# A change to a kernel

A Trainium2 kernel in Tile. Each change is traced through the code before it is run; then its result is given, and at the end why.

## The inputs

From the reference program:

~~~python
kernel_name = 'mk_hybrid_d1_jaxref_r4_9c7f5c'
~~~

The reference program's inputs, by name, type and shape:

~~~text
L0_attn_a_x: float32 [2, 1024, 512]
L0_attn_a_Wq: float32 [512, 512]
L0_attn_a_bq: float32 [512]
L0_attn_a_Wk: float32 [512, 512]
L0_attn_a_bk: float32 [512]
L0_attn_a_Wv: float32 [512, 512]
L0_attn_a_bv: float32 [512]
L0_attn_a_Wbeta: float32 [512, 4]
L0_attn_a_bbeta: float32 [4]
L0_attn_a_Walpha: float32 [512, 4]
L0_attn_a_balpha: float32 [4]
L0_attn_b_W_q: float32 [512, 512]
L0_attn_b_W_k: float32 [512, 512]
L0_attn_b_W_v: float32 [512, 512]
L0_attn_b_W_o: float32 [512, 512]
L0_ffn_wq_gate: int32 [1408, 512]
L0_ffn_s_gate: float32 [1408]
L0_ffn_wq_up: int32 [1408, 512]
L0_ffn_s_up: float32 [1408]
L0_ffn_wq_down: int32 [512, 1408]
L0_ffn_s_down: float32 [512]
~~~

## The kernel

This version passes the check below. Lines that stand in the diff are not repeated here, as marked.

~~~python
# ... lines 1 to 5 stand in the diff
from concourse.masks import make_identity
from concourse._compat import with_exitstack
F32 = mybir.dt.float32
F32R = mybir.dt.float32r
I32 = mybir.dt.int32
AF = mybir.ActivationFunctionType
ALU = mybir.AluOpType
AX = mybir.AxisListType
P = 128
D = 512
KD = D // P
T = 1024
NB = 2
NT = NB * T // P
H = 4
HID = 1408
KH = HID // P
ST = 4
NST = NT // ST
# ... lines 25 to 37 stand in the diff
    pp = ctx.enter_context(tc.tile_pool(name="psum", bufs=8, space=bass.MemoryType.PSUM))
    def psum(name):
        return pp.tile([P, 512], F32, tag="ps", name=name)
    ident = cp.tile([P, P], F32, name="ident")
    make_identity(nc, ident)
    ones = cp.tile([P, P], F32, name="ones")
    nc.gpsimd.memset(ones, 1.0)
    le = cp.tile([P, P], F32, name="le")
    nc.gpsimd.affine_select(
        out=le, in_=ones, compare_op=ALU.is_ge, fill=0.0, base=0, pattern=[[1, P]], channel_multiplier=-1
# ... lines 48 to 66 stand in the diff
        nc.tensor.matmul(ps, lhs_lo, rhs_hi, start=False, stop=last)
    def new_xT(name):
# ... lines 69 to 76 stand in the diff
        mv = mp.tile([P, 2], F32, tag="mv", name=f"mv_{name}")
        nc.vector.bn_aggr(mv, bn)
        ve = mp.tile([P, 1], F32, tag="ve", name=f"ve_{name}")
        nc.vector.tensor_scalar(ve, mv[:, 1:2], EPS, None, ALU.add)
        rs = mp.tile([P, 1], F32, tag="rs", name=f"rs_{name}")
# ... lines 82 to 169 stand in the diff
            zb, za = z[:, :, 0:4], z[:, :, 4:8]
            e = sm([2, ST, 4], "e")
            nc.vector.scalar_tensor_tensor(e[:, 0], zb, -1.0, zb, ALU.mult, ALU.max)
            nc.vector.tensor_scalar(e[:, 1], za, -87.0, None, ALU.max)
            nc.scalar.activation(e, e, AF.Exp, scale=-1.0)
            u = sm([2, ST, 4], "u")
            nc.vector.tensor_scalar(u, e, 1.0, None, ALU.add)
            r = sm([2, ST, 4], "r")
            nc.vector.reciprocal(r, u)
            la = sm([ST, 4], "la")
            nc.vector.tensor_scalar(la, r[:, 1], 1e-6, None, ALU.add)
            nc.scalar.activation(la, la, AF.Ln)
            lu = sm([ST, 4], "lu")
            nc.scalar.activation(lu, u[:, 0], AF.Ln)
            c = sm([ST, 4], "c")
            nc.vector.scalar_tensor_tensor(c, u[:, 0], 1.0, e[:, 0], ALU.subtract, ALU.subtract)
            nc.vector.tensor_tensor(c, c, r[:, 0], ALU.mult)
# ... lines 187 to 207 stand in the diff
                mm3(
                    ps,
                    w[:, h * P : (h + 1) * P],
                    w[:, 512 + h * P : 512 + (h + 1) * P],
                    xh[:, k, :],
                    xl[:, k, :],
                    k == 0,
# ... lines 215 to 244 stand in the diff
                ps = psum(f"p{nm}{t}")
# ... lines 246 to 257 stand in the diff
            s1 = mp.tile([P, H], F32, tag="s1", name=f"s1{t}")
# ... lines 259 to 265 stand in the diff
                nc.vector.tensor_tensor(s2, s1, ec[:, 1, i, :], ALU.mult)
                kw = tl("kw", t)
                nc.gpsimd.tensor_tensor(kw, kf, s2.unsqueeze(2).to_broadcast([P, H, P]), ALU.mult)
            kva[t] = kb, kw, v
        def scores(t):
            st, i = divmod(t, ST)
            kb, kw, v = kva[t]
            pkT = psum(f"pkT{t}").rearrange("p (h c) -> p h c", h=H)
# ... lines 274 to 280 stand in the diff
                for h in range(H):
                    nc.tensor.matmul(pd[:, h, :], kw[:, h, :], v[:, h, :], start=True, stop=True)
                new = tl("state", t, pool=a3)
                if t % NC == 0:
                    nc.vector.tensor_copy(new, pd)
                else:
                    old = tl("sdec", t)
                    nc.gpsimd.tensor_tensor(
                        old, sta[t], ec[:, 2, i, :].unsqueeze(2).to_broadcast([P, H, P]), ALU.mult
                    )
                    nc.vector.tensor_tensor(new, pd, old, ALU.add)
                sta[t + 1] = new
            if t > 0:
                chunk_out(t - 1)
            pS = psum(f"pS{t}").rearrange("p (h c) -> p h c", h=H)
            for h in range(H):
                nc.tensor.matmul(pS[:, h, :], kT[:, h, :], qTa[st][:, h, bass.ts(i, P)], start=True, stop=True)
            at = tl("at", t)
            nc.vector.tensor_tensor(at, pS, deca[t], ALU.mult)
            ata[t] = at
        def chunk_out(t):
            st, i = divmod(t, ST)
            v = kva[t][2]
            ec = sca[st][1]
            xr = xp.tile([P, D], F32, tag="xres", name=f"xra{t}")
            nc.sync.dma_start(out=xr, in_=x_in[t * P : (t + 1) * P, :])
            xr3 = xr.rearrange("p (h c) -> p h c", h=H)
            pl = psum(f"pl{t}").rearrange("p (h c) -> p h c", h=H)
            for h in range(H):
                nc.tensor.matmul(pl[:, h, :], ata[t][:, h, :], v[:, h, :], start=True, stop=True)
            nc.vector.tensor_tensor(xr3, pl, xr3, ALU.add)
            if t % NC > 0:
                pg = psum(f"pg{t}").rearrange("p (h c) -> p h c", h=H)
                for h in range(H):
                    nc.tensor.matmul(
                        pg[:, h, :], qTa[st][:, h, bass.ts(i, P)], sta[t][:, h, :], start=True, stop=True
                    )
                for h in range(H):
                    nc.vector.scalar_tensor_tensor(
# ... lines 320 to 382 stand in the diff
                    for s in range(2):
                        ps = psum(f"pgu{nm}{st}_{j}_{s}")
                        for k in range(KD):
                            w = wgu[j][:, s * 512 + k * P : s * 512 + (k + 1) * P]
                            nc.tensor.matmul(ps, w, xh[:, k, :], start=k == 0, stop=False)
                            nc.tensor.matmul(ps, w, xl[:, k, :], start=False, stop=k == KD - 1)
                        pgu.append(ps)
                    sg = fp.tile([P, 512], F32, tag="sg", name=f"sg{nm}{st}_{j}")
                    nc.scalar.activation(sg, pgu[0], AF.Silu, scale=sg_s[:, j : j + 1])
                    hh = f1.tile([P, 512], F32R, tag="hh", name=f"hh{nm}{st}_{j}")
                    hl = f1.tile([P, 512], F32R, tag="hl", name=f"hl{nm}{st}_{j}")
# ... lines 394 to 425 stand in the diff
            xh, xl = xT
            qh = b1.tile([P, KD, 512], F32R, tag="qh", name=f"qh{name}")
            ql = b1.tile([P, KD, 512], F32R, tag="ql", name=f"ql{name}")
            for m in range(KD):
                ps = psum(f"pqb{name}_{m}")
                for k in range(KD):
                    mm3(
                        ps,
                        wm[k][:, m * P : (m + 1) * P],
                        wm[k][:, 512 + m * P : 512 + (m + 1) * P],
                        xh[:, k, :],
                        xl[:, k, :],
                        k == 0,
                        k == KD - 1,
                    )
                split(qh[:, m, :], ql[:, m, :], ps)
            return qh, ql
        def scores_b(b, i):
            t = b * NK + i
            qh, ql = qTs[b, i // ST]
            cs = bass.ts(i % ST, P)
            pS = []
            mx = mp.tile([P, 2], F32, tag="mx", name=f"mx{t}")
            for s in range(2):
                xh, xl = xTs[b, s]
                ps = psum(f"psc{t}_{s}")
                for k in range(KD):
                    mm3(ps, qh[:, k, cs], ql[:, k, cs], xh[:, k, :], xl[:, k, :], k == 0, k == KD - 1)
                nc.vector.tensor_reduce(mx[:, s : s + 1], ps, AX.X, ALU.max)
                pS.append(ps)
            nm = mp.tile([P, 1], F32, tag="nm", name=f"nm{t}")
            nc.vector.tensor_tensor(nm, mx[:, 0:1], mx[:, 1:2], ALU.max)
            nc.vector.tensor_scalar(nm, nm, -SC, None, ALU.mult)
            pe = bp.tile([P, T], F32, tag="pe", name=f"pe{t}")
            rs = mp.tile([P, 2], F32, tag="rsum", name=f"rsum{t}")
            for s in range(2):
                nc.scalar.activation(
                    pe[:, s * 512 : (s + 1) * 512],
                    pS[s],
                    AF.Exp,
                    bias=nm,
                    scale=SC,
                    accum_out=rs[:, s : s + 1],
                )
            ri = mp.tile([P, 1], F32, tag="ri", name=f"ri{t}")
            nc.vector.tensor_tensor(ri, rs[:, 0:1], rs[:, 1:2], ALU.add)
            nc.vector.reciprocal(ri, ri)
            pes[t] = pe, ri
        def probs_T(b, i):
            t = b * NK + i
            pe, ri = pes[t]
            pts = []
            for s in range(2):
                ps = psum(f"ppt{t}_{s}").rearrange("p (k c) -> p k c", k=4)
                for k in range(4):
                    nc.tensor.transpose(ps[:, k, :], pe[:, (s * 4 + k) * P : (s * 4 + k + 1) * P], ident)
                th = bp.tile([P, 4, P], F32R, tag=f"pth{s}", name=f"pth{t}_{s}")
                tlo = bp.tile([P, 4, P], F32R, tag=f"ptl{s}", name=f"ptl{t}_{s}")
                split(th, tlo, ps)
                pts.append((th, tlo))
            ptT[t] = pts, ri
        def out_b(b, i):
            t = b * NK + i
            pts, ri = ptT[t]
            xr = xp.tile([P, D], F32, tag="xres", name=f"xrb{t}")
            nc.sync.dma_start(out=xr, in_=x2[t])
            po = psum(f"pob{t}")
            for k in range(NK):
                th, tlo = pts[k // 4]
                mm3(po, th[:, k % 4, :], tlo[:, k % 4, :], vs[b, k][0], vs[b, k][1], k == 0, k == NK - 1)
            nc.vector.scalar_tensor_tensor(xr, po, ri, xr, ALU.mult, ALU.add)
            nc.sync.dma_start(out=x3[t], in_=xr)
        def v_tile(b, kt):
            xh, xl = xTs[b, kt // ST]
            cs = bass.ts(kt % ST, P)
            ps = psum(f"pvb{b}_{kt}")
            for k in range(KD):
                w = wvo[k]
                mm3(ps, xh[:, k, cs], xl[:, k, cs], w[:, 0:512], w[:, 512:1024], k == 0, k == KD - 1)
            h_ = b1.tile([P, 512], F32R, tag=f"vh{kt}", name=f"vh{b}_{kt}")
            l_ = b1.tile([P, 512], F32R, tag=f"vl{kt}", name=f"vl{b}_{kt}")
# ... lines 507 to 527 stand in the diff
            for i in range(NK):
                if i + 1 < NK:
# ... lines 530 to 543 stand in the diff
    c = np.ascontiguousarray
    n = {k: np.asarray(v) for k, v in i.items()}
    def hid_cols(w):
        return w.T.reshape(KD, P, KH, P).transpose(2, 1, 0, 3)
    return {
        "x": c(n[A + "x"].reshape(NB * T, D)),
        "Wq": c(n[A + "Wq"]),
# ... lines 551 to 560 stand in the diff
        "Wo": c(n[B + "W_o"]),
        "wgu": c(
# ... lines 563 to 571 stand in the diff
    import concourse.tile as _tile
    from concourse import mybir as _mybir
    from concourse.bass_utils import run_bass_kernel_spmd as _run
    nc = _bacc.Bacc("TRN2", target_bir_lowering=False, num_devices=1)
    arrays, args = {}, {}
    for name, v in _layouts(inputs).items():
        arrays[f"in_{name}"] = v
        args[name] = nc.dram_tensor(
            f"in_{name}", v.shape, _mybir.dt.from_np(v.dtype), kind="ExternalInput"
        ).ap()
    o = nc.dram_tensor("out_0", (NB * T, D), F32, kind="ExternalOutput").ap()
    with _tile.TileContext(nc, schedule_with_timeline_sim=True) as tc:
        hybrid_block_kernel(tc, args, o)
    r = _run(nc, [arrays], core_ids=[0])
    return r.results[0]["out_0"].reshape(NB, T, D)
~~~

## The check

Each version is built for the chip and then run in the instruction-level simulator with its race detector on. The run must end, and the outputs must be finite and agree with the reference within bounds. A version can fail by a data race, a semaphore race, a deadlock, NaN or inf, wrong values, a read of memory that it has not written, or a refusal by the build. The simulator fills memory that was never written with NaN and refuses most reads of bytes that still belong to an earlier tile. Tile gives a tile its slot at its first write; tiles of one tag take their slots in the order in which the code first writes them, while other ready work may be reordered; a deadlock over slots is found when the kernel is built.

## Change 1, to the kernel above

~~~diff
--- before.py
+++ after.py
@@ -1,5 +1,5 @@
 import math
-from contextlib import ExitStack
+from contextlib import ExitStack, nullcontext
 import concourse.bass as bass
 import concourse.tile as tile
 from concourse import mybir
@@ -25,13 +25,15 @@
 NC = T // P
 EPS = 1e-5
 ZERO_POINT = 128.0
+WARM = 8
 @with_exitstack
 def hybrid_block_kernel(ctx: ExitStack, tc: tile.TileContext, a, out):
     nc = tc.nc
     cp = ctx.enter_context(tc.tile_pool(name="const", bufs=1))
     wp = ctx.enter_context(tc.tile_pool(name="weights", bufs=12))
-    sp = ctx.enter_context(tc.tile_pool(name="stage", bufs=2))
+    sp = ctx.enter_context(tc.tile_pool(name="stage", bufs=4))
     xp = ctx.enter_context(tc.tile_pool(name="x", bufs=2))
+    yp = ctx.enter_context(tc.tile_pool(name="y", bufs=1))
     tp = ctx.enter_context(tc.tile_pool(name="xT", bufs=3))
     mp = ctx.enter_context(tc.tile_pool(name="small", bufs=4))
     dp = ctx.enter_context(tc.tile_pool(name="dram", bufs=1, space=bass.MemoryType.DRAM))
@@ -48,19 +50,27 @@
     )
     gt = cp.tile([P, P], F32, name="gt")
     nc.vector.tensor_tensor(gt, ones, le, ALU.subtract)
-    gt_r = cp.tile([P, P], F32R, name="gt_r")
-    nc.vector.tensor_copy(gt_r, gt)
+    fold_f = cp.tile([48, 8], F32, name="fold_f")
+    nc.vector.tensor_reduce(
+        fold_f, ident[0:48, 0:64].rearrange("p (a b c) -> p c a b", a=2, b=4)[:, :, :, 0:2], AX.XY, ALU.add
+    )
+    fold = cp.tile([48, 8], F32R, name="fold")
+    nc.vector.tensor_copy(fold, fold_f)
     mhalf = cp.tile([P, 1], F32, name="mhalf")
     nc.gpsimd.memset(mhalf, -0.5)
-    def split(hi, lo, src):
+    def split(hi, lo, src, eng=None):
         nc.scalar.copy(hi, src)
-        nc.vector.tensor_tensor(lo, src, hi.bitcast(F32), ALU.subtract)
-    def load_split(tag, src_ap, name):
-        stg = sp.tile([P, 1024], F32, tag="stg", name=f"stg_{name}")
-        nc.sync.dma_start(out=stg[:, 0:512], in_=src_ap)
+        (eng or nc.vector).tensor_tensor(lo, src, hi.bitcast(F32), ALU.subtract)
+    def load_split(tag, src_ap, name, eng=None):
+        stg = sp.tile([P, 512], F32, tag="stg", name=f"stg_{name}")
+        nc.sync.dma_start(out=stg, in_=src_ap)
         w = wp.tile([P, 1024], F32R, tag=tag, name=name)
-        split(w[:, 0:512], w[:, 512:1024], stg[:, 0:512])
+        split(w[:, 0:512], w[:, 512:1024], stg, eng)
         return w
+    def load_codes(dst, src_ap, name):
+        stg = sp.tile([P, 512], I32, tag="stg", name=f"stg_{name}")
+        nc.sync.dma_start(out=stg, in_=src_ap)
+        nc.gpsimd.tensor_scalar(dst, stg, -ZERO_POINT, 1.0, ALU.add, ALU.mult)
     def mm3(ps, lhs_hi, lhs_lo, rhs_hi, rhs_lo, first, last):
         nc.tensor.matmul(ps, lhs_hi, rhs_hi, start=first, stop=False)
         nc.tensor.matmul(ps, lhs_hi, rhs_lo, start=False, stop=False)
@@ -69,8 +79,8 @@
         xh = tp.tile([P, KD, 512], F32R, tag="xh", name=f"xh_{name}")
         xl = tp.tile([P, KD, 512], F32R, tag="xl", name=f"xl_{name}")
         return xh, xl
-    def layernorm_T(src, xT, i, name):
-        xin = xp.tile([P, D], F32, tag="xin", name=f"xin_{name}")
+    def layernorm(src, name, tag="xin"):
+        xin = xp.tile([P, D], F32, tag=tag, name=f"xin_{name}")
         nc.sync.dma_start(out=xin, in_=src)
         bn = mp.tile([P, 6], F32, tag="bn", name=f"bn_{name}")
         nc.vector.bn_stats(bn, xin)
@@ -82,88 +92,128 @@
         nc.gpsimd.tensor_tensor(rs, ve, mhalf, ALU.pow)
         xn = xp.tile([P, D], F32, tag="xn", name=f"xn_{name}")
         nc.vector.tensor_scalar(xn, xin, mv[:, 0:1], rs, ALU.subtract, ALU.mult)
+        return xn
+    def layernorm_T(src, xT, i, name, tag="xin"):
+        xn = layernorm(src, name, tag)
         ps = psum(f"pxT_{name}").rearrange("p (k c) -> p k c", k=KD)
         for k in range(KD):
             nc.tensor.transpose(ps[:, k, :], xn[:, k * P : (k + 1) * P], ident)
         xh, xl = xT
         cs = bass.ts(i, P)
         split(xh[:, :, cs], xl[:, :, cs], ps)
-    bq_s = cp.tile([P, H], F32, name="bq_s")
-    bk_b = cp.tile([P, D], F32, name="bk_b")
-    bv_b = cp.tile([P, D], F32, name="bv_b")
-    bab_b = cp.tile([P, 2 * H], F32, name="bab_b")
-    sg_s = cp.tile([P, KH], F32, name="sg_s")
-    su_s = cp.tile([P, KH], F32, name="su_s")
-    sd_b = cp.tile([P, D], F32, name="sd_b")
+    cols = cp.tile([P, H + 2 * KH], F32, name="cols")
+    bq_s, sg_s, su_s = cols[:, 0:H], cols[:, H : H + KH], cols[:, H + KH : H + 2 * KH]
+    rows = cp.tile([P, 3 * D + 2 * H], F32, name="rows")
+    bk_b, bv_b, sd_b = (rows[:, n * D : (n + 1) * D] for n in range(3))
+    bab_b = rows[:, 3 * D : 3 * D + 2 * H]
     def load_consts():
-        nc.sync.dma_start(out=bq_s, in_=a["bq"])
-        nc.sync.dma_start(out=bk_b, in_=a["bk"].partition_broadcast(P))
-        nc.sync.dma_start(out=bv_b, in_=a["bv"].partition_broadcast(P))
-        nc.sync.dma_start(out=bab_b, in_=a["bab"].partition_broadcast(P))
-        nc.sync.dma_start(out=sg_s, in_=a["sg"])
-        nc.sync.dma_start(out=su_s, in_=a["su"])
-        nc.sync.dma_start(out=sd_b, in_=a["sd"].partition_broadcast(P))
+        nc.sync.dma_start(out=cols, in_=a["cols"])
+        nc.sync.dma_start(out=rows, in_=a["rows"].partition_broadcast(P))
     x_in = a["x"]
     x1 = [dp.tile([P, D], F32, tag=f"x1_{t}", name=f"x1_{t}") for t in range(NT)]
     x2 = [dp.tile([P, D], F32, tag=f"x2_{t}", name=f"x2_{t}") for t in range(NT)]
     x3 = [dp.tile([P, D], F32, tag=f"x3_{t}", name=f"x3_{t}") for t in range(NT)]
+    cl_d = [dp.tile([16, P], F32, tag=f"cl_{g}", name=f"cl_{g}") for g in range(NST)]
+    vo_d = [dp.tile([P, 1024], F32, tag=f"vo_{k}", name=f"vo_{k}") for k in range(KD)]
     m_d = [dp.tile([P, 1024], F32, tag=f"m_{k}", name=f"m_{k}") for k in range(KD)]
-    vo_d = [dp.tile([P, 1024], F32, tag=f"vo_{k}", name=f"vo_{k}") for k in range(KD)]
-    def weight_product(pool, lhsT_d, rhs_d, dst, name):
-        lw, rw = [], []
+    def weight_product(lhsT_d, rhs_d, name):
+        ps = [psum(f"p{name}{m}") for m in range(KD)]
         for k in range(KD):
-            lw.append(load_split("w4", lhsT_d[k * P : (k + 1) * P, :], f"{name}l{k}"))
-            rw.append(load_split("w4", rhs_d[k * P : (k + 1) * P, :], f"{name}r{k}"))
-        for m in range(KD):
-            ps = psum(f"p{name}{m}")
-            for k in range(KD):
+            lw = load_split("w4", lhsT_d[k * P : (k + 1) * P, :], f"{name}l{k}")
+            rw = load_split("w4", rhs_d[k * P : (k + 1) * P, :], f"{name}r{k}", nc.gpsimd)
+            for m in range(KD):
                 mm3(
-                    ps,
-                    lw[k][:, m * P : (m + 1) * P],
-                    lw[k][:, 512 + m * P : 512 + (m + 1) * P],
-                    rw[k][:, 0:512],
-                    rw[k][:, 512:1024],
+                    ps[m],
+                    lw[:, m * P : (m + 1) * P],
+                    lw[:, 512 + m * P : 512 + (m + 1) * P],
+                    rw[:, 0:512],
+                    rw[:, 512:1024],
                     k == 0,
                     k == KD - 1,
                 )
-            w = pool.tile([P, 1024], F32R, tag="wsp", name=f"{name}s{m}")
-            split(w[:, 0:512], w[:, 512:1024], ps)
-            nc.sync.dma_start(out=dst[m], in_=w.bitcast(F32))
+            yield ps
+    def spill(pool, tag, ps, dst, name):
+        for m in range(KD):
+            hi, lo = (pool.tile([P, 512], F32R, tag=tag, name=f"{name}{m}_{j}") for j in range(2))
+            split(hi, lo, ps[m])
+            nc.sync.dma_start(out=dst[m][:, 0:512], in_=hi.bitcast(F32))
+            nc.sync.dma_start(out=dst[m][:, 512:1024], in_=lo.bitcast(F32))
+    lnT, lnY = {}, {}
+    def ln_step(src, nm, st, i):
+        if i < ST:
+            if i == 0:
+                lnY[nm, st] = yp.tile([P, 4, KD, ST, 32], F32, tag="y", name=f"y_{nm}{st}")
+            t = st * ST + i
+            xn = layernorm(src[t], f"{nm}{t}")
+            nc.vector.transpose(
+                lnY[nm, st][:, :, :, i, :], xn.rearrange("p (k b q) -> p b k q", k=KD, b=4)
+            )
+        if i == ST - 1:
+            y = lnY.pop((nm, st))
+            xh, xl = lnT[nm, st] = new_xT(f"{nm}{st}")
+            xf = xl.bitcast(F32).rearrange("p k (i b q) -> p (k i) b q", i=ST, b=4)
+            for b in range(4):
+                for c in range(4):
+                    nc.sync.dma_start(
+                        out=xf[32 * b : 32 * (b + 1), :, c, :],
+                        in_=y[32 * c : 32 * (c + 1), b].rearrange("p k i q -> p (k i) q"),
+                    )
+        if i == ST:
+            xh, xl = lnT[nm, st]
+            for k in range(KD):
+                split(xh[:, k, :], xl[:, k, :], xl[:, k, :].bitcast(F32))
     with ExitStack() as actx:
         ap = actx.enter_context(tc.tile_pool(name="attn_a", bufs=2))
         a1 = actx.enter_context(tc.tile_pool(name="attn_a1", bufs=1))
         a3 = actx.enter_context(tc.tile_pool(name="attn_a3", bufs=3))
-        xTa, sca, qTa, kva, ata, deca, sta = {}, {}, {}, {}, {}, {}, {}
+        normed = {}
+        xTa, aba, gta, sca, qTa, kva, ata, deca, sta = {}, {}, {}, {}, {}, {}, {}, {}, {}
         wqkv = {}
-        wab = a1.tile([P, KD, 16], F32R, name="wab")
+        wab = a1.tile([P, KD, 48], F32R, name="wab")
         def load_wab():
-            stg = sp.tile([P, 1024], F32, tag="stg", name="stg_ab")
-            abs_ = stg[:, 0 : KD * 8].rearrange("p (k c) -> p k c", k=KD)
-            nc.sync.dma_start(out=abs_, in_=a["Wab"].rearrange("(k p) c -> p k c", p=P))
-            split(wab[:, :, 0:8], wab[:, :, 8:16], abs_)
+            stg = sp.tile([P, 512], F32, tag="stg", name="stg_ab")
+            ab = stg[:, 0 : KD * 8].rearrange("p (k c) -> p k c", k=KD)
+            nc.sync.dma_start(out=ab, in_=a["Wab"].rearrange("(k p) c -> p k c", p=P))
+            for c in (0, 32):
+                split(wab[:, :, c : c + 8], wab[:, :, c + 8 : c + 16], ab)
+            nc.vector.tensor_scalar(
+                wab[:, :, 16:32], ident[:, 0 : KD * 16].rearrange("p (k c) -> p k c", k=KD), 0.0, None, ALU.mult
+            )
         def load_wqkv(nm):
-            wqkv[nm] = [load_split("w4", a[nm][k * P : (k + 1) * P, :], f"{nm}{k}") for k in range(KD)]
+            wqkv[nm] = [
+                load_split("w4", a[nm][k * P : (k + 1) * P, :], f"{nm}{k}", nc.gpsimd if k % 2 else None)
+                for k in range(KD)
+            ]
+        xa = [x_in[t * P : (t + 1) * P, :] for t in range(NT)]
         def ln_tile(t):
             st, i = divmod(t, ST)
             if i == 0:
                 xTa[st] = new_xT(f"a{st}")
-            layernorm_T(x_in[t * P : (t + 1) * P, :], xTa[st], i, f"a{t}")
-        def gates(st):
+            tag = "xres" if t < 8 and t % 4 > 1 else "xin"
+            layernorm_T(xa[t], xTa[st], i, f"a{t}", tag)
+        def gate_proj(st):
             xh, xl = xTa[st]
             pab = psum(f"pab{st}")
+            for k in range(KD):
+                nc.tensor.matmul(pab[0:48, :], wab[:, k, :], xh[:, k, :], start=k == 0, stop=False)
+                nc.tensor.matmul(pab[0:48, :], wab[:, k, :], xl[:, k, :], start=False, stop=k == KD - 1)
+            ab = ap.tile([48, 512], F32R, tag="ab", name=f"ab{st}")
+            nc.scalar.copy(ab, pab[0:48, :])
+            nc.vector.tensor_tensor(ab[32:48, :], pab[32:48, :], ab[32:48, :].bitcast(F32), ALU.subtract)
+            aba[st] = ab
+        def gates(st):
+            ab = aba[st]
+            pz = psum(f"pz{st}")
             for i in range(ST):
-                cs = bass.ts(i, P)
-                o = pab[:, i * 8 : (i + 1) * 8]
-                for k in range(KD):
-                    mm3(
-                        o, xh[:, k, cs], xl[:, k, cs], wab[:, k, 0:8], wab[:, k, 8:16], k == 0, k == KD - 1
-                    )
+                nc.tensor.matmul(
+                    pz[:, i * 8 : (i + 1) * 8], ab[:, bass.ts(i, P)], fold, start=True, stop=True
+                )
             def sm(shape, nm, dt=F32):
                 return a3.tile([P] + shape, dt, tag=nm, name=f"{nm}_{st}")
             z = sm([ST, 8], "z")
             nc.vector.tensor_tensor(
                 z,
-                pab[:, 0 : ST * 8].rearrange("p (i c) -> p i c", i=ST),
+                pz[:, 0 : ST * 8].rearrange("p (i c) -> p i c", i=ST),
                 bab_b.unsqueeze(1).to_broadcast([P, ST, 8]),
                 ALU.add,
             )
@@ -187,21 +237,35 @@
             nc.vector.tensor_tensor(lu, lu, c, ALU.subtract)
             beta = sm([ST, 4], "beta")
             nc.vector.scalar_tensor_tensor(beta, zb, 0.0, lu, ALU.max, ALU.add)
-            la_h = sm([ST, 4], "la_h", F32R)
-            la_l = sm([ST, 4], "la_l", F32R)
-            nc.vector.tensor_copy(la_h, la)
-            nc.vector.tensor_tensor(la_l, la, la_h.bitcast(F32), ALU.subtract)
+            gta[st] = beta, la
+        def decays(st):
+            beta, la = gta[st]
             pcum = psum(f"pcum{st}")
             la2 = la.rearrange("p i h -> p (i h)")
-            for n, m in enumerate((le, gt, ones)):
+            for n, m in enumerate((le, gt)):
                 nc.tensor.matmul(pcum[:, n * 16 : (n + 1) * 16], m, la2, start=True, stop=True)
-            ec = sm([3, ST, 4], "ec")
-            nc.scalar.activation(ec.rearrange("p n i h -> p (n i h)"), pcum[:, 0:48], AF.Exp)
-            sca[st] = beta, ec, la_h, la_l
+            ec = a3.tile([P, 3, ST, 4], F32, tag="ec", name=f"ec_{st}")
+            ecf = ec.rearrange("p n i h -> p (n i h)")
+            nc.scalar.activation(ecf[:, 0:32], pcum[:, 0:32], AF.Exp)
+            ncl = a3.tile([P, 16], F32, tag="ncl", name=f"ncl_{st}")
+            nc.vector.tensor_scalar(ncl, pcum[:, 0:16], -1.0, None, ALU.mult)
+            nc.vector.tensor_tensor(ecf[:, 32:48], pcum[:, 16:32], ncl, ALU.subtract)
+            nc.scalar.activation(ecf[:, 32:48], ecf[:, 32:48], AF.Exp)
+            sca[st] = beta, ec, ncl
+        def decay_rows(st):
+            ncl = sca[st][2]
+            pr = psum(f"pr{st}")
+            nc.tensor.transpose(pr[0:16, 0:P], ncl, ident)
+            clr = ap.tile([16, P], F32, tag="clr", name=f"clr_{st}")
+            nc.vector.tensor_copy(clr, pr[0:16, 0:P])
+            nc.sync.dma_start(out=cl_d[st], in_=clr)
         def q_head(st, h):
             xh, xl = xTa[st]
             if h == 0:
+                gate_proj(st)
                 qTa[st] = ap.tile([P, H, 512], F32, tag="qT", name=f"qT{st}")
+            if h == 3 and st > 0:
+                decay_rows(st)
             ps = psum(f"pq{st}_{h}")
             for k in range(KD):
                 w = wqkv["Wq"][k]
@@ -215,30 +279,37 @@
                     k == KD - 1,
                 )
             nc.scalar.activation(qTa[st][:, h, :], ps, AF.Identity, bias=bq_s[:, h : h + 1])
+            if h == 1:
+                gates(st)
+            if h == 2 and st > 0:
+                decays(st)
         def tl(nm, t, dt=F32, pool=None):
             return (pool or ap).tile([P, H, P], dt, tag=nm, name=f"{nm}{t}")
         def decay(t):
             st, i = divmod(t, ST)
-            _, _, la_h, la_l = sca[st]
-            parg = psum(f"parg{t}")
-            ms = []
-            for j, l in enumerate((la_h, la_l)):
-                m = tl(f"m{j}", t, F32R)
-                nc.gpsimd.tensor_tensor(
-                    m,
-                    le.unsqueeze(1).to_broadcast([P, H, P]),
-                    l[:, i, :].bitcast(F32).unsqueeze(2).to_broadcast([P, H, P]),
-                    ALU.mult,
-                )
-                nc.tensor.matmul(parg, gt_r, m.rearrange("p h c -> p (h c)"), start=j == 0, stop=j == 1)
+            ncl = sca[st][2]
+            row = tl("row", t)
+            nc.sync.dma_start(
+                out=row.rearrange("p h c -> p (h c)"),
+                in_=cl_d[st][i * H : (i + 1) * H, :].rearrange("h c -> (h c)").partition_broadcast(P),
+            )
+            nc.gpsimd.affine_select(
+                out=row,
+                in_=row,
+                compare_op=ALU.is_ge,
+                fill=1e30,
+                base=0,
+                pattern=[[0, H], [1, P]],
+                channel_multiplier=-1,
+            )
             dec = tl("dec", t)
-            nc.scalar.activation(dec.rearrange("p h c -> p (h c)"), parg, AF.Exp)
-            nc.gpsimd.tensor_tensor(dec, dec, le.unsqueeze(1).to_broadcast([P, H, P]), ALU.mult)
+            for h in range(H):
+                n = i * H + h
+                nc.scalar.activation(dec[:, h, :], row[:, h, :], AF.Exp, bias=ncl[:, n : n + 1], scale=-1.0)
             deca[t] = dec
         def kv_tile(t):
             st, i = divmod(t, ST)
             xh, xl = xTa[st]
-            beta, ec, _, _ = sca[st]
             cs = bass.ts(i, P)
             kv = []
             for nm, b in (("Wk", bk_b), ("Wv", bv_b)):
@@ -246,12 +317,17 @@
                 for k in range(KD):
                     w = wqkv[nm][k]
                     mm3(ps, xh[:, k, cs], xl[:, k, cs], w[:, 0:512], w[:, 512:1024], k == 0, k == KD - 1)
-                o = tl(f"s{nm}", t, pool=a3)
+                o = tl(f"s{nm}", t, pool=a3 if nm == "Wv" else ap)
                 nc.vector.tensor_tensor(o.rearrange("p h d -> p (h d)"), ps, b, ALU.add)
                 kv.append(o)
-            kf, v = kv
+            kva[t] = kv
+        def k_norm(t, after=None):
+            st, i = divmod(t, ST)
+            beta, ec, _ = sca[st]
+            kf, v = kva[t]
             sq = tl("sq", t)
-            nc.scalar.activation(sq, kf, AF.Square)
+            with tc.issue_after(after) if after is not None else nullcontext():
+                squared = nc.scalar.activation(sq, kf, AF.Square).ins
             ss = mp.tile([P, H], F32, tag="ss", name=f"ss{t}")
             nc.vector.tensor_reduce(ss, sq, AX.X, ALU.add)
             nc.vector.tensor_scalar(ss, ss, 1e-24, None, ALU.max)
@@ -259,7 +335,8 @@
             nc.gpsimd.tensor_tensor(s1, ss, mhalf.to_broadcast([P, H]), ALU.pow)
             nc.vector.tensor_tensor(s1, s1, beta[:, i, :], ALU.mult)
             kb = tl("kb", t)
-            nc.vector.tensor_tensor(kb, kf, s1.unsqueeze(2).to_broadcast([P, H, P]), ALU.mult)
+            scaled = nc.vector.tensor_tensor(kb, kf, s1.unsqueeze(2).to_broadcast([P, H, P]), ALU.mult).ins
+            normed[t] = squared, scaled
             kw = None
             if t % NC < NC - 1:
                 s2 = mp.tile([P, H], F32, tag="s2", name=f"s2{t}")
@@ -274,7 +351,9 @@
             for h in range(H):
                 nc.tensor.transpose(pkT[:, h, :], kb[:, h, :], ident)
             kT = tl("kT", t)
-            nc.scalar.copy(kT, pkT)
+            copied = nc.scalar.copy(kT, pkT).ins
+            if t + 1 < NT:
+                k_norm(t + 1, copied)
             if kw is not None:
                 ec = sca[st][1]
                 pd = psum(f"pd{t}").rearrange("p (h c) -> p h c", h=H)
@@ -320,63 +399,75 @@
                         xr3[:, h, :], pg[:, h, :], ec[:, 0, i, h : h + 1], xr3[:, h, :], ALU.mult, ALU.add
                     )
             nc.sync.dma_start(out=x1[t], in_=xr)
-        with tc.tile_pool(name="prep", bufs=2) as pool:
-            weight_product(pool, a["WqT"], a["WkT"], m_d, "M")
-            for t in range(4):
+        pw = psum("warm")
+        for i in range(WARM):
+            nc.tensor.matmul(pw[:, 0:P], ones, ones, start=i == 0, stop=i == WARM - 1)
+        prep = weight_product(a["WqT"], a["WkT"], "M")
+        for k in range(KD):
+            pm = next(prep)
+            for t in ((0,), (1, 2), (3,), ())[k]:
                 ln_tile(t)
-            weight_product(pool, a["WvT"], a["Wo"], vo_d, "V")
-            load_wab()
-            load_consts()
+        load_wab()
+        load_consts()
         load_wqkv("Wq")
-        gates(0)
+        spill(ap, "sWk", pm, m_d, "M")
         for i in range(4):
+            q_head(0, i)
             ln_tile(4 + i)
-            q_head(0, i)
-            if i == 1:
-                load_wqkv("Wk")
-                load_wqkv("Wv")
-            if i == 2:
-                decay(0)
+        load_wqkv("Wk")
+        load_wqkv("Wv")
         kv_tile(0)
-        gates(1)
+        decays(0)
+        decay_rows(0)
+        k_norm(0)
+        decay(0)
+        ln_at = {}
+        for src, nm, g, its in (
+            (xa, "a", 2, (0, 0, 1, 1, 2)),
+            (xa, "a", 3, (2, 3, 4, 5, 7)),
+            (x1, "f", 0, (8, 9, 10, 11, 14)),
+        ):
+            for i, t in enumerate(its):
+                ln_at.setdefault(t, []).append((src, nm, g, i))
         for t in range(NT):
-            if t + 8 < NT:
-                ln_tile(t + 8)
-                if t % ST == ST - 1:
-                    gates(t // ST + 2)
             if t + 4 < NT:
                 q_head(*divmod(t + 4, ST))
             if t + 1 < NT:
                 kv_tile(t + 1)
                 decay(t + 1)
             scores(t)
+            with ExitStack() as late:
+                for ins in normed.get(t + 1, ()):
+                    late.enter_context(tc.issue_after(ins))
+                for step in ln_at.get(t, ()):
+                    ln_step(*step)
+                    if step[1] == "a":
+                        xTa[step[2]] = lnT.get(step[1:3])
+            if t == NT - 2:
+                prep = weight_product(a["WvT"], a["Wo"], "V")
+            if t >= NT - 2:
+                next(prep)
+        next(prep)
         chunk_out(NT - 1)
-    def ffn(src, dst, nm):
+        spill(a3, "state", next(prep), vo_d, "V")
+    def ffn(src, dst, nm, after):
         with ExitStack() as fctx:
             fp = fctx.enter_context(tc.tile_pool(name=f"ffn{nm}", bufs=2))
             f1 = fctx.enter_context(tc.tile_pool(name=f"ffn1{nm}", bufs=KH))
             wgu, wd = [], []
             for j in range(KH):
-                stg = sp.tile([P, 1024], I32, tag="stg", name=f"stg_gu{nm}{j}")
-                nc.sync.dma_start(out=stg, in_=a["wgu"][j])
                 w = wp.tile([P, 1024], F32R, tag="w4", name=f"wgu{nm}{j}")
-                nc.gpsimd.tensor_scalar(w, stg, -ZERO_POINT, 1.0, ALU.add, ALU.mult)
+                for s in range(2):
+                    cs = bass.ts(s, 512)
+                    load_codes(w[:, cs], a["wgu"][j][:, cs], f"gu{nm}{j}_{s}")
                 wgu.append(w)
             for j in range(KH):
-                stg = sp.tile([P, 1024], I32, tag="stg", name=f"stg_d{nm}{j}")
-                nc.sync.dma_start(out=stg[:, 0:512], in_=a["wd"][j])
                 w = f1.tile([P, 512], F32R, tag="wd", name=f"wd{nm}{j}")
-                nc.gpsimd.tensor_scalar(w, stg[:, 0:512], -ZERO_POINT, 1.0, ALU.add, ALU.mult)
+                load_codes(w, a["wd"][j], f"d{nm}{j}")
                 wd.append(w)
-            def ln_st(st):
-                xT = new_xT(f"{nm}{st}")
-                for i in range(ST):
-                    t = st * ST + i
-                    layernorm_T(src[t], xT, i, f"{nm}{t}")
-                return xT
-            nxt = ln_st(0)
             for st in range(NST):
-                xh, xl = nxt
+                xh, xl = lnT[nm, st]
+                steps = list(after) if st == NST - 1 else [(src, nm, st + 1, i) for i in range(ST + 1)]
                 hT = []
                 for j in range(KH):
                     pgu = []
@@ -394,32 +485,41 @@
                     nc.vector.scalar_tensor_tensor(sg, pgu[1], su_s[:, j : j + 1], sg, ALU.mult, ALU.mult)
                     split(hh, hl, sg)
                     hT.append((hh, hl))
-                if st + 1 < NST:
-                    nxt = ln_st(st + 1)
+                    if steps and (len(steps) > 1 or j == KH - 1):
+                        ln_step(*steps.pop(0))
                 for i in range(ST):
+                    for step in steps:
+                        ln_step(*step)
+                    steps = []
                     t = st * ST + i
                     cs = bass.ts(i, P)
                     xr = xp.tile([P, D], F32, tag="xres", name=f"xr{nm}{t}")
                     nc.sync.dma_start(out=xr, in_=src[t])
-                    ps = psum(f"po{nm}{t}")
-                    for j in range(KH):
-                        hh, hl = hT[j]
-                        nc.tensor.matmul(ps, hh[:, cs], wd[j], start=j == 0, stop=False)
-                        nc.tensor.matmul(ps, hl[:, cs], wd[j], start=False, stop=j == KH - 1)
                     o = fp.tile([P, 512], F32, tag="o", name=f"o{nm}{t}")
-                    nc.vector.tensor_tensor(o, ps, sd_b, ALU.mult)
-                    nc.gpsimd.tensor_tensor(xr, o, xr, ALU.add)
-                    nc.sync.dma_start(out=dst[t], in_=xr)
-    ffn(x1, x2, "f")
+                    last = nm == "g" and t == NT - 1
+                    for ds in [slice(0, 256), slice(256, 512)] if last else [slice(0, 512)]:
+                        ps = psum(f"po{nm}{t}_{ds.start}")[:, ds]
+                        for j in range(KH):
+                            hh, hl = hT[j]
+                            nc.tensor.matmul(ps, hh[:, cs], wd[j][:, ds], start=j == 0, stop=False)
+                            nc.tensor.matmul(ps, hl[:, cs], wd[j][:, ds], start=False, stop=j == KH - 1)
+                        nc.vector.tensor_tensor(o[:, ds], ps, sd_b[:, ds], ALU.mult)
+                        add = nc.vector if last else nc.gpsimd
+                        add.tensor_tensor(xr[:, ds], o[:, ds], xr[:, ds], ALU.add)
+                        if last:
+                            nc.sync.dma_start(out=dst[t][:, ds], in_=xr[:, ds])
+                    if not last:
+                        nc.sync.dma_start(out=dst[t], in_=xr)
+    ffn(x1, x2, "f", [(x2, "b", g, i) for g in range(2) for i in range(ST)] + [(x2, "b", g, ST) for g in range(2)])
     SC = 1.0 / math.sqrt(D)
     NK = T // P
     with ExitStack() as bctx:
         bp = bctx.enter_context(tc.tile_pool(name="attn_b", bufs=2))
         b1 = bctx.enter_context(tc.tile_pool(name="attn_b1", bufs=1))
         wm, wvo = [], []
-        for dst, d in ((wm, m_d), (wvo, vo_d)):
+        for dst, d, n in ((wm, m_d, "wm"), (wvo, vo_d, "wvo")):
             for k in range(KD):
-                w = wp.tile([P, 1024], F32R, tag="w4", name=f"wb{len(dst)}_{d is m_d}")
+                w = wp.tile([P, 1024], F32R, tag="w4", name=f"{n}{k}")
                 nc.sync.dma_start(out=w.bitcast(F32), in_=d[k])
                 dst.append(w)
         def q_proj(xT, name):
@@ -507,21 +607,17 @@
             split(h_, l_, ps)
             vs[b, kt] = h_, l_
         xTs, qTs, pes, ptT, vs = {}, {}, {}, {}, {}
-        def ln_half(b, s):
-            xTs[b, s] = new_xT(f"b{b}_{s}")
-            for i in range(ST):
-                t = b * NK + s * ST + i
-                layernorm_T(x2[t], xTs[b, s], i, f"b{t}")
-        ln_half(0, 0)
-        ln_half(0, 1)
         for b in range(NB):
+            if b == 0:
+                xTs[0, 0], xTs[0, 1] = lnT["b", 0], lnT["b", 1]
             qTs[b, 0] = q_proj(xTs[b, 0], f"{b}_0")
             if b > 0:
                 out_b(b - 1, NK - 1)
             for kt in range(4):
                 v_tile(b, kt)
             if b > 0:
-                ln_half(b, 1)
+                ln_step(x2, "b", 2 * b + 1, 4)
+            xTs[b, 1] = lnT["b", 2 * b + 1]
             scores_b(b, 0)
             for kt in range(4, 8):
                 v_tile(b, kt)
@@ -530,14 +626,21 @@
                     scores_b(b, i + 1)
                 if i == 2:
                     qTs[b, 1] = q_proj(xTs[b, 1], f"{b}_1")
-                if i == 4 and b + 1 < NB:
-                    ln_half(b + 1, 0)
+                nxt = (x2, "b", 2 * b + 2) if b + 1 < NB else (x3, "g", 0)
+                if i < 4:
+                    ln_step(*nxt, i)
+                if i == 6:
+                    ln_step(*nxt, 4)
+                    if b + 1 < NB:
+                        xTs[b + 1, 0] = lnT["b", 2 * b + 2]
+                if b + 1 < NB and i >= 4:
+                    ln_step(x2, "b", 2 * b + 3, i - 4)
                 probs_T(b, i)
                 if i > 0:
                     out_b(b, i - 1)
         out_b(NB - 1, NK - 1)
     out_t = [out[t * P : (t + 1) * P, :] for t in range(NT)]
-    ffn(x3, out_t, "g")
+    ffn(x3, out_t, "g", [])
 def _layouts(i):
     import numpy as np
     A, B, F = "L0_attn_a_", "L0_attn_b_", "L0_ffn_"
@@ -551,10 +654,19 @@
         "Wk": c(n[A + "Wk"]),
         "Wv": c(n[A + "Wv"]),
         "Wab": c(np.concatenate([n[A + "Wbeta"], n[A + "Walpha"]], axis=1)),
-        "bq": c(n[A + "bq"].reshape(H, P).T),
-        "bk": c(n[A + "bk"]),
-        "bv": c(n[A + "bv"]),
-        "bab": c(np.concatenate([n[A + "bbeta"], n[A + "balpha"]])),
+        "cols": c(
+            np.concatenate(
+                [
+                    n[A + "bq"].reshape(H, P).T,
+                    n[F + "s_gate"].reshape(KH, P).T,
+                    n[F + "s_up"].reshape(KH, P).T,
+                ],
+                axis=1,
+            )
+        ),
+        "rows": c(
+            np.concatenate([n[A + "bk"], n[A + "bv"], n[F + "s_down"], n[A + "bbeta"], n[A + "balpha"]])
+        ),
         "WqT": c(n[B + "W_q"].T),
         "WkT": c(n[B + "W_k"].T),
         "WvT": c(n[B + "W_v"].T),
@@ -563,9 +675,6 @@
             np.stack([hid_cols(n[F + "wq_gate"]), hid_cols(n[F + "wq_up"])], axis=2).reshape(KH, P, 1024)
         ),
         "wd": c(n[F + "wq_down"].T.reshape(KH, P, D)),
-        "sg": c(n[F + "s_gate"].reshape(KH, P).T),
-        "su": c(n[F + "s_up"].reshape(KH, P).T),
-        "sd": c(n[F + "s_down"]),
     }
 def kernel(**inputs):
     import concourse.bacc as _bacc
~~~

### Trace

1. Hunks in diff order.
   - Imports gain `nullcontext`; `WARM = 8` is new.
   - Pools: `stage` goes to 4 bufs with 2 KiB tiles, and a `y` pool with one 8 KiB slot is new.
   - `gt_r` goes; `fold_f` and `fold` [48,8] arrive. `split` takes an engine, and `load_codes` is new.
   - `layernorm` is split out of `layernorm_T`. Constants merge into `cols` and `rows`. `cl_d` in DRAM is new.
   - `weight_product` becomes a generator holding four PSUM tiles; `spill` and `ln_step` are new.
   - `wab` grows to 48 columns. `gate_proj`, `gates`, `decays`, `decay_rows`, `decay` and `k_norm` are rearranged.
   - The main loop takes a table `ln_at` with `issue_after`. `ffn` takes `after` and halves the last output tile. Attention b takes `ln_step`.
   - `_layouts` packs `cols` and `rows`.

2. Space is close, so bytes per partition, small tiles padded to 32.
   - const: four 512 tiles, `fold_f` and `fold` 64, `mhalf` 32, `cols` 128, `rows` 6176, giving 8448.
   - weights 49152, stage 4*2048 = 8192, x 12288, y 8192, xT 49152, small 11 tags*4*32 = 1408. Base 136832.
   - Attention a: `qT` 16384; nine 2048 tags twice 36864; `ab` 4096; `clr` 1024; `attn_a3` 3*5120 = 15360; `wab` 768. Total 211328.
   - ffn: `sg` and `o` 8192, 11*(2048*3) = 67584. Total 212608.
   - Attention b: 24576+49152, total 210560.
   - The Trainium skill's SBUF page gives about 208 KiB usable after the descriptor scratch, or 212992. All three fit, ffn by only a few hundred bytes, which leaves some doubt because the figure is approximate.

3. Does `ln_step` transpose correctly? The skill's VectorE page says the transpose works in 32x32 blocks. So `y[32c+q, b, k, i, r]` holds xn[32c+r, k*128+32b+q]. The DMA sends partitions 32c.. of `y[..., b]` to partitions 32b.. of `xf[:, (k i), c, :]`, which is token i*128+32c+r. The 16 DMAs cover every b and c, hence all of `xl`. Then `split(xh, xl, xl.bitcast(F32))` copies hi before subtracting in place. Correct and fully written.

4. Are the tiles present when used? Group a2 has its (0,0,1,1,2): `new_xT` at t=1, split at t=2, first use `q_head(2,0)` at t=4. Group a3 has (2,3,4,5,7): split at t=7, used at t=8. f0 reads x1[0..3] at t=8..11, written by `chunk_out` at t=1..4. The three xT slots: a3 takes a0's at t=5, and a0 ended with `kv_tile(3)` at t=2. f0 takes a1's at t=11, ended at t=6. The single `y` slot is popped and sent before the next group begins in every sequence.

5. Later groups. ffn f at st=3 has 10 steps: j=0..8 pop nine, j=10 pops the last. These need x2[0..7], stored at st=0 and 1. In attention b, group 3 reaches `new_xT` at i=7 of b=0 and takes b0's slot, whose last reader is `scores_b(0,7)` at i=6. Its split comes at b=1 before `xTs[1,1]` is used. g0 takes b1's slot, idle after b=0. No cycle there.

6. Gate arithmetic: `wab` columns are hi 0-7, lo 8-15, zeros 16-31, hi and lo again 32-47. `ab[32:48]` becomes the rounding residual of the same rows. `fold` sums identity columns from a in {0,32}, b in {0,8}, so rows 0-15 and 32-47 are added and 16-31 dropped. Both operands of the subtraction start at partition 32, one in PSUM. Each `pz` group is a single start/stop matmul; the PSUM page says `first_mm` clears bits, not data, so earlier columns survive.

7. Decay: old `parg` summed la over s<p<=c, equal to cl[c]-cl[s]. New: `ncl` is -cl, `row` broadcasts ncl[c], and activation gives exp(-row+ncl[s]), the same value. Where c<s, `affine_select` puts 1e30 and Exp of about -1e30 is 0, no inf. The third `ec` block is the gt sum minus `ncl`, which is the whole chunk's sum. `cl_d` rows i*H+h match the (i h) order. `decay_rows(1)` runs at t=3 inside `q_head(1,3)`, ahead of `decay(4)`; both touch Tile-tracked DRAM tiles.

8. Could slots deadlock? `w4`: M takes 8, Wq 4, then Wk and Wv reuse M's 8. V at t=14 takes Wq's four, free after t=11; its later pairs use Wk/Wv slots, free after `kv_tile(15)` at t=14. PSUM: `pm` holds 4 of 8 while ln tiles use one at a time, and `spill` reads them before the next `q_head`. V's four leave four for `scores(15)`.

9. `qT2` at t=4 needs `qT0`, last read by `chunk_out(3)` inside `scores(4)`, later in code. Does a new edge close a cycle? The stalled activation holds one bank, `pq2_0`; the remaining work to `pg3` needs only the other seven. `issue_after` edges run from `copied` of `scores(t)` to `k_norm(t+1)` to the ln steps, all forward and none from qT2 back to `chunk_out`. `sWk` with two bufs: `k_norm(t)` finished with kf in `scores(t-1)`. `kw(t+1)` and `kw(t)` coexist in two slots.

10. `k_norm(t+1)` reads `sca`: at t=3 it needs group 1, whose `decays(1)` ran at t=2. `kva[t]` is rebound to (kb, kw, v) before `scores(t)`. GpSimd `split` receives only staged SBUF data, never PSUM. `spill` uses ScalarE and VectorE on PSUM.

11. The last ffn tile uses a separate PSUM tile for each half, with matching `ds` slices on `wd`, `sd_b`, `xr` and the output. `rows` has 1544 values in the order sliced; `cols` 26. `pw` is written and never read, harmless.

12. Forecast: no fault follows from the lines. The riskiest access is the in-place `xl` built by 16 DMAs, closed by full coverage and the later split; the SBUF margin of a few hundred bytes is the main residual doubt. A pass is expected.

Verdict before the run: it passes the check (chance of passing: 80 in 100).

### Result

The version passed the check.

## Why change 1 passed

A near version produced NaN or inf:

~~~text
NonfiniteError: cl_1_149 has 65536 nan elements, 100%
~~~

From that version to this one:

~~~diff
--- before.py
+++ after.py
@@ -419,6 +419,6 @@
         kv_tile(0)
         decays(0)
+        decay_rows(0)
         k_norm(0)
-        decay_rows(0)
         decay(0)
         ln_at = {}
@@ -431,9 +431,9 @@
                 ln_at.setdefault(t, []).append((src, nm, g, i))
         for t in range(NT):
+            if t + 4 < NT:
+                q_head(*divmod(t + 4, ST))
             if t + 1 < NT:
                 kv_tile(t + 1)
                 decay(t + 1)
-            if t + 4 < NT:
-                q_head(*divmod(t + 4, ST))
             scores(t)
             with ExitStack() as late:
~~~

The change is most easily broken at the DRAM hand-over of the decay rows. `decay(t)` now broadcasts `cl_d[st]` into `row`, and only `decay_rows(st)` writes that tile.

For later groups the write sits in `q_head(st, h)` under `if h == 3 and st > 0`. At t=3 the passing loop first calls `q_head(*divmod(t + 4, ST))`, which is `q_head(1, 3)`. This runs `decay_rows(1)`, and only afterwards does `decay(t + 1)`, that is `decay(4)`, read `cl_d[1]`. Tile then sees a write followed by a read and orders them. Groups 2 and 3 repeat this at t=7 and t=11.

The near version called `kv_tile(t + 1)` and `decay(t + 1)` before `q_head`. `sca[1]` already existed from t=2, so Python raised nothing, but `decay(4)` read `cl_d[1]` before any instruction had written it.

The message names tile `cl_1`, all NaN. The 65536 elements it counts equal 128 partitions times 4*128 row values, which is the broadcast read; the tile itself holds 16*128. The reader is therefore likely the `row` DMA of `decay(4)`, although the message names no instruction.

The deciding rule, that tracing order fixes which write a read sees, follows from Tile's dependency tracking. The NaN fill is the checker's.

On a chip. No chip run of this version is shown, and a pass in the simulator leaves that open.

The trace in hindsight. The forecast was right. Step 7 decided it: "`decay_rows(1)` runs at t=3 inside `q_head(1,3)`, ahead of `decay(4)`", which is exactly the order the near version reversed. The recounted space totals hold: 211328, 212608 and 210560 bytes, with only a few hundred left in ffn. Step 2 rested on an approximate limit, and the pass settles that the pools fit. Steps 8 and 9 argued slot cycles from the order of the code, and the pass settles that the build found no deadlock.

To carry over. When a change passes data through a DRAM tile whose write is hidden inside another helper at a particular trip, compute the trip of the first read and check that the writing call is traced before it, because handles that already exist let the code build in either order.
